# A change to a kernel

A Trainium2 kernel in Tile for eight cores. Each change is traced through the code before it is run; then its result is given, and at the end why.

## The reference

~~~python
import numpy as np
import jax
import jax.numpy as jnp
def _softmax(x, axis=-1):
    return jax.nn.softmax(x, axis=axis)
def _gelu(x):
    return jax.nn.gelu(x, approximate=True)
def _silu(x):
    return jax.nn.silu(x)
def _sigmoid(x):
    return jax.nn.sigmoid(x)
def _layernorm(x, axis=-1, eps=1e-05):
    m = jnp.mean(x, axis=axis, keepdims=True)
    v = jnp.var(x, axis=axis, keepdims=True)
    return (x - m) / jnp.sqrt(v + eps)
def _scatter_add(tgt, idx, src, axis=0):
    return tgt.at[idx].add(src)
def _segment_sum(src, seg, n):
    return jax.ops.segment_sum(src, seg, n)
kernel_name = 'mk_flamingo_gated_d1_seqx_r8_214b67'
def setup_float32(seed: int=0):
    np.random.seed(seed)
    _w = jnp.asarray
    def _rec_inputs():
        import jax
        import jax.numpy as jnp
        _rk = jax.random.key(0)
        x = -0.0002928 + 1 * jax.random.normal(jax.random.fold_in(_rk, 1), (32, 64, 256), jnp.float32)
        _lenS = 64 - jax.random.randint(jax.random.fold_in(_rk, 7), (32,), 0, max(1, 64 // 4) + 1, jnp.int32)
        _lenS2 = 64 - jax.random.randint(jax.random.fold_in(_rk, 8), (32,), 0, max(1, 64 // 4) + 1, jnp.int32)
        _ctx_2048P = jax.random.normal(jax.random.fold_in(_rk, 11), (32, 16, 256), jnp.float32)
        _ctx_2048c = jax.random.dirichlet(jax.random.fold_in(_rk, 511), 0.3 * jnp.ones((16,), jnp.float32), (32, 64))
        _ctx_2048t = jnp.einsum('bsk,bkd->bsd', _ctx_2048c, _ctx_2048P)
        _ctx_2048t = _ctx_2048t * jax.lax.rsqrt(jnp.mean(jnp.square(_ctx_2048t)) + 1e-12) * 0.953939
        ctx_2048 = -1.39393e-06 + 0.999914 * (_ctx_2048t + 0.3 * jax.random.normal(jax.random.fold_in(_rk, 611), (32, 64, 256), jnp.float32))
        _g = jax.random.normal(jax.random.fold_in(_rk, 9001), (2, 1), jnp.float32)
        _g = jnp.sign(_g) * jnp.maximum(jnp.abs(_g), 1.0) + (_g == 0) * 1.0
        g_xattn = _g[0]
        g_ffn = _g[1]
        return (x, ctx_2048, g_xattn, g_ffn)
    x, ctx_2048, g_xattn, g_ffn = _rec_inputs()
    def _L0_xattn_setup():
        import jax, jax.numpy as jnp
        import numpy as np
        HEADS = 8
        DIM_HEAD = 64
        HIDDEN = HEADS * DIM_HEAD
        key = jax.random.key(0)
        ks = jax.random.split(key, 5)
        b, dim, n = (4, 64, 256)
        ctx_dim, m = (64, 256)
        x = jax.random.normal(ks[0], (b, dim, n), dtype=jnp.float32)
        context = jax.random.normal(ks[1], (b, ctx_dim, m), dtype=jnp.float32)
        Wq = jax.random.normal(ks[2], (HIDDEN, dim), dtype=jnp.float32) / np.sqrt(dim).astype(np.float32)
        Wkv = jax.random.normal(ks[3], (2 * HIDDEN, ctx_dim), dtype=jnp.float32) / np.sqrt(ctx_dim).astype(np.float32)
        Wout = jax.random.normal(ks[4], (dim, HIDDEN), dtype=jnp.float32) / np.sqrt(HIDDEN).astype(np.float32)
        bout = jnp.zeros((dim,), dtype=jnp.float32)
        return {'x': x, 'context': context, 'Wq': Wq, 'Wkv': Wkv, 'Wout': Wout, 'bout': bout}
    _L0_xattn_all = _L0_xattn_setup()
    _L0_xattn_in = {k: v for k, v in _L0_xattn_all.items() if k in ('Wq', 'Wkv', 'Wout', 'bout')}
    del _L0_xattn_all
    def _L0_ffn_setup():
        import jax, jax.numpy as jnp
        import numpy as np
        B, S, DIM = (2, 256, 256)
        INTER = 128
        E = 8
        K = 2
        N_SHARED = 1
        ROUTE_SCALE = 1.0
        key = jax.random.key(0)
        ks = jax.random.split(key, 8)
        s_in = 1.0 / np.sqrt(DIM)
        s_hid = 1.0 / np.sqrt(INTER)
        return {'x': jax.random.normal(ks[0], (B, S, DIM), dtype=jnp.float32), 'gate_w': jax.random.normal(ks[1], (E, DIM), dtype=jnp.float32) * s_in, 'w1': jax.random.normal(ks[2], (E, INTER, DIM), dtype=jnp.float32) * s_in, 'w2': jax.random.normal(ks[3], (E, DIM, INTER), dtype=jnp.float32) * s_hid, 'w3': jax.random.normal(ks[4], (E, INTER, DIM), dtype=jnp.float32) * s_in, 'ws1': jax.random.normal(ks[5], (N_SHARED * INTER, DIM), dtype=jnp.float32) * s_in, 'ws2': jax.random.normal(ks[6], (DIM, N_SHARED * INTER), dtype=jnp.float32) * s_hid, 'ws3': jax.random.normal(ks[7], (N_SHARED * INTER, DIM), dtype=jnp.float32) * s_in}
    _L0_ffn_all = _L0_ffn_setup()
    _L0_ffn_in = {k: v for k, v in _L0_ffn_all.items() if k in ('gate_w', 'w1', 'w2', 'w3', 'ws1', 'ws2', 'ws3')}
    del _L0_ffn_all
    return {'x': x, 'ctx_2048': ctx_2048, 'g_xattn': g_xattn, 'g_ffn': g_ffn, 'L0_xattn_Wq': _L0_xattn_in['Wq'], 'L0_xattn_Wkv': _L0_xattn_in['Wkv'], 'L0_xattn_Wout': _L0_xattn_in['Wout'], 'L0_xattn_bout': _L0_xattn_in['bout'], 'L0_ffn_gate_w': _L0_ffn_in['gate_w'], 'L0_ffn_w1': _L0_ffn_in['w1'], 'L0_ffn_w2': _L0_ffn_in['w2'], 'L0_ffn_w3': _L0_ffn_in['w3'], 'L0_ffn_ws1': _L0_ffn_in['ws1'], 'L0_ffn_ws2': _L0_ffn_in['ws2'], 'L0_ffn_ws3': _L0_ffn_in['ws3']}
def reference_float32(x, ctx_2048, g_xattn, g_ffn, L0_xattn_Wq, L0_xattn_Wkv, L0_xattn_Wout, L0_xattn_bout, L0_ffn_gate_w, L0_ffn_w1, L0_ffn_w2, L0_ffn_w3, L0_ffn_ws1, L0_ffn_ws2, L0_ffn_ws3):
    import jax
    import jax.numpy as jnp
    def _L0_xattn_ref(x, context, Wq, Wkv, Wout, bout):
        import jax, jax.numpy as jnp
        import numpy as np
        HEADS = 8
        DIM_HEAD = 64
        HIDDEN = HEADS * DIM_HEAD
        b = x.shape[0]
        q = jnp.einsum('oc,bcn->bon', Wq, x)
        kv = jnp.einsum('oc,bcm->bom', Wkv, context)
        k, v = jnp.split(kv, 2, axis=1)
        split_heads = lambda t: t.reshape(b, HEADS, DIM_HEAD, t.shape[-1])
        q, k, v = (split_heads(q), split_heads(k), split_heads(v))
        sim = jnp.einsum('bhdi,bhdj->bhij', q, k)
        attn = jax.nn.softmax(sim, axis=-1)
        out = jnp.einsum('bhij,bhdj->bhid', attn, v)
        out = jnp.transpose(out, (0, 1, 3, 2)).reshape(b, HIDDEN, -1)
        return jnp.einsum('oc,bcn->bon', Wout, out) + bout[None, :, None]
    def _L0_ffn_ref(x, gate_w, w1, w2, w3, ws1, ws2, ws3):
        import jax, jax.numpy as jnp
        import numpy as np
        B, S, DIM = (2, 256, 256)
        INTER = 128
        E = 8
        K = 2
        N_SHARED = 1
        ROUTE_SCALE = 1.0
        shape = x.shape
        xf = x.reshape(-1, DIM)
        scores = jax.nn.softmax(xf @ gate_w.T, axis=-1)
        weights, idx = jax.lax.top_k(scores, K)
        weights = weights * ROUTE_SCALE
        h = jnp.einsum('td,eid->eti', xf, w1)
        g = jax.nn.silu(h) * jnp.einsum('td,eid->eti', xf, w3)
        eo = jnp.einsum('eti,edi->etd', g, w2)
        comb = jnp.einsum('tke,tk->te', jax.nn.one_hot(idx, E, dtype=xf.dtype), weights)
        y = jnp.einsum('etd,te->td', eo, comb)
        z = jax.nn.silu(xf @ ws1.T) * (xf @ ws3.T) @ ws2.T
        return (y + z).reshape(shape)
    x = x + jnp.tanh(g_xattn[0]) * _L0_xattn_ref(_layernorm(x, axis=-1), ctx_2048, L0_xattn_Wq, L0_xattn_Wkv, L0_xattn_Wout, L0_xattn_bout)
    x = x + jnp.tanh(g_ffn[0]) * _L0_ffn_ref(_layernorm(x, axis=-1), L0_ffn_gate_w, L0_ffn_w1, L0_ffn_w2, L0_ffn_w3, L0_ffn_ws1, L0_ffn_ws2, L0_ffn_ws3)
    return x
_drawn_inputs = setup_float32
def setup_float32(seed=0):
    import zlib
    import numpy as np
    out = dict(_drawn_inputs(seed))
    spreads = {'L0_xattn_bout': (0.0, 0.1)}
    factors = {}
    for name, (base, spread) in spreads.items():
        noise = np.random.default_rng([zlib.crc32(name.encode()), seed]).standard_normal(out[name].shape)
        drawn = base * np.exp(spread * noise) if base else spread * noise
        out[name] = jnp.asarray(drawn.astype(out[name].dtype))
    for name, factor in factors.items():
        out[name] = (out[name] * factor).astype(out[name].dtype)
    return out
def setup_inputs():
    return {k: jnp.asarray(v).astype(jnp.bfloat16) for k, v in setup_float32(0).items()}
def reference(**inputs):
    out = reference_float32(**{k: v.astype(jnp.float32) for k, v in inputs.items()})
    return jax.tree.map(lambda v: v.astype(jnp.bfloat16), out)
~~~

## The kernel

This version passes the check below.

~~~python
import contextlib
import concourse.bass as bass
import concourse.tile as tile
from concourse import mybir
from concourse.libnrt import PhysicalAddress
from concourse.masks import make_identity
from concourse.replica_groups import get_dma_mask_from_physical, logical_to_physical_core_id
F32 = mybir.dt.float32
BF16 = mybir.dt.bfloat16
I32 = mybir.dt.int32
ALU = mybir.AluOpType
ACTF = mybir.ActivationFunctionType
ENG = mybir.EngineType
CORES = ("core_a", "core_b", "hbm")
NB = 4
H = 8
EPS = 1e-5
SHIFT = 40.0
DEN_MIN, DEN_MAX = 1e-26, 1e35
PRE = "L0_ffn_"
def input_shard_spec():
    return {
        "x": (CORES, None, None),
        "ctx_2048": (CORES, None, None),
        PRE + "w1": (CORES, None, None),
        PRE + "w2": (CORES, None, None),
        PRE + "w3": (CORES, None, None),
        PRE + "ws1": (CORES, None),
        PRE + "ws2": (CORES, None),
        PRE + "ws3": (CORES, None),
    }
def kernel(tc, ins, outs):
    nc = tc.nc
    x, ctx = ins["x"], ins["ctx_2048"]
    wq, wkv, wout, bout = (ins["L0_xattn_" + k] for k in ("Wq", "Wkv", "Wout", "bout"))
    gate_w, w1, w2, w3 = (ins[PRE + k] for k in ("gate_w", "w1", "w2", "w3"))
    ws1, ws2, ws3 = (ins[PRE + k] for k in ("ws1", "ws2", "ws3"))
    out = outs[0]
    groups = [list(range(8))]
    with (
        tc.sbuf_pool(name="const", bufs=1) as cp,
        tc.sbuf_pool(name="work", bufs=2) as wp,
        tc.tile_pool(name="pm", bufs=4, space=bass.MemoryType.PSUM) as pm,
    ):
        attn = contextlib.ExitStack()
        psim = attn.enter_context(tc.tile_pool(name="psim", bufs=2, space=bass.MemoryType.PSUM))
        every = cp.tile([128, 8, 512], BF16, name="every")
        wall = cp.tile([128, 8, 912], BF16, name="wall")
        with (
            tc.collective(replica_groups=groups, shared_outs=[every[:], wall[:]], sems=2) as cc,
            tc.manual_schedule(engines={ENG.PE, ENG.Activation, ENG.DVE, ENG.SP, ENG.Pool}),
        ):
            w_sem, o_sem = cc.sems
            x_sb = cp.tile([128, 2, 256], BF16, name="x_sb")
            ctx_sb = cp.tile([128, 2, 256], BF16, name="ctx_sb")
            ctx_sw = cp.tile([128, 2, 256], BF16, name="ctx_sw")
            wq_sb = cp.tile([128, 4, 64], BF16, name="wq_sb")
            wkv_sb = cp.tile([128, 4, 64], BF16, name="wkv_sb")
            wout_sb = cp.tile([64, H * 64], BF16, name="wout_sb")
            bo = cp.tile([128, 1], BF16, name="bo")
            g_sb = cp.tile([128, 2], BF16, name="g_sb")
            cr = ctx.rearrange("(t b) c n -> b c t n", b=2)
            wkr = wkv.rearrange("(p q) c -> q p c", q=128)
            warm = cp.tile([128, 512], BF16, name="warm")
            nc.vector.memset(warm[:], 0.0)
            nc.sync.dma_start(out=x_sb[:], in_=x.rearrange("(t b) c n -> (b c) t n", b=2))
            nc.scalar.dma_start(out=wq_sb[:], in_=wq.rearrange("(p q) c -> q p c", q=128))
            nc.sync.dma_start(out=wkv_sb[:], in_=wkr[:, 0:4])
            tbl = cp.tile([128, 1], F32, name="tbl")
            nc.vector.memset(tbl[:], 0.0)
            shift = cp.tile([128, 1], F32, name="shift")
            nc.vector.memset(shift[:], -SHIFT)
            nc.scalar.activation(tbl[:], tbl[:], ACTF.Exp)
            nc.sync.dma_start(out=ctx_sb[:], in_=ctx.rearrange("(t b) c n -> (b c) t n", b=2))
            nc.sync.dma_start(out=ctx_sw[64:128], in_=cr[0])
            nc.sync.dma_start(out=ctx_sw[0:64], in_=cr[1])
            we_sb = cp.tile([128, 6, 128], BF16, name="we_sb")
            sg_sb = cp.tile([128, 256], BF16, name="sg_sb")
            nc.gpsimd.memset(sg_sb[:], 0.0)
            wv_z = cp.tile([128, 4, 128], BF16, name="wv_z")
            nc.gpsimd.memset(wv_z[:], 0.0)
            nc.sync.dma_start(out=we_sb[:, 0:2].rearrange("p k d -> p (k d)"), in_=w1[0])
            nc.scalar.dma_start(out=we_sb[:, 2:4].rearrange("p k d -> p (k d)"), in_=w3[0])
            nc.sync.dma_start(out=we_sb[:, 4:6], in_=w2[0].rearrange("(k d) i -> d k i", k=2))
            nc.scalar.dma_start(out=sg_sb[0:16], in_=ws1[:, :])
            nc.sync.dma_start(out=sg_sb[16:32], in_=ws3[:, :])
            nc.sync.dma_start(out=sg_sb[32:64, 0:128], in_=ws2[:, :])
            nc.sync.dma_start(out=sg_sb[64:72], in_=gate_w[:, :])
            nc.sync.dma_start(out=wout_sb[:], in_=wout[:, :])
            nc.sync.dma_start(out=g_sb[:, 0:1], in_=ins["g_xattn"][None, :].to_broadcast([128, 1]))
            for r in range(2):
                k = slice(64 * r, 64 * r + 64)
                nc.sync.dma_start(out=wv_z[k, :, k], in_=wkr[k, 4:8])
            nc.sync.dma_start(out=bo[0:64], in_=bout[:, None])
            nc.sync.dma_start(out=bo[64:128], in_=bout[:, None])
            nc.sync.dma_start(out=g_sb[:, 1:2], in_=ins["g_ffn"][None, :].to_broadcast([128, 1]))
            m_z = cp.tile([128, 2, 4, 128], BF16, name="m_z")
            mhalf = cp.tile([128, 1], F32, name="mhalf")
            nc.vector.memset(mhalf[:], -0.5)
            ident = cp.tile([128, 128], BF16, name="ident")
            make_identity(nc, ident[:])
            ctxT = cp.tile([128, 2, 2, 2, 65], BF16, name="ctxT")
            nc.gpsimd.memset(ctxT[:, :, :, :, 64:65], 1.0)
            wm_ps = pm.tile([128, 512], F32, name="wm_ps", tag="m")
            for _ in range(6):
                nc.tensor.matmul(wm_ps[:], warm[:, 0:128], warm[:], start=True, stop=True)
            def ln_tiles():
                return (wp.tile([128, 2], F32, name="mv", tag="mv"), wp.tile([128, 1], F32, name="rs", tag="rs"),
                        wp.tile([128, 6], F32, name="st", tag="st"))
            def ln_rstd(ln):
                mv, rs, st = ln
                nc.vector.bn_aggr(mv[:], st[:])
                nc.gpsimd.tensor_scalar(rs[:], mv[:, 1:2], EPS, None, ALU.add)
                nc.gpsimd.tensor_tensor(rs[:], rs[:], mhalf[:], ALU.pow)
            def ln_stats(src):
                ln = ln_tiles()
                nc.vector.bn_stats(ln[2][:], src)
                ln_rstd(ln)
                return ln
            def ln_apply(dst, src, mr, eng=nc.vector):
                eng.tensor_scalar(dst, src, mr[0][:, 0:1], mr[1][:], ALU.subtract, ALU.mult)
            xn = [cp.tile([128, 256], BF16, name=f"xn{t}") for t in range(2)]
            mr0 = ln_stats(x_sb[:, 0])
            mr1 = ln_stats(x_sb[:, 1])
            ln_apply(xn[1][:], x_sb[:, 1], mr1, nc.gpsimd)
            nc.gpsimd.memset(m_z[:], 0.0)
            a_sb = [cp.tile([128, 2, 2, 64], BF16, name=f"a_sb{q}") for q in range(2)]
            a_ps = psim.tile([128, 2, 512], F32, name="a_ps", tag="s")
            for p in range(4):
                for c in range(2):
                    for r in range(2):
                        k = slice(64 * r, 64 * r + 64)
                        nc.tensor.matmul(a_ps[64 * c:64 * c + 64, r, 64 * p:64 * p + 64], wq_sb[k, p, :], wkv_sb[k, p, :], start=True, stop=True)
            av_ps = a_ps[:, :, 0:256].rearrange("q r (p c) -> q p r c", p=4)
            nc.scalar.copy(a_sb[0][:], av_ps[:, 0:2])
            ln_apply(xn[0][:], x_sb[:, 0], mr0)
            nc.vector.tensor_copy(a_sb[1][:], av_ps[:, 2:4])
            for n in (512, 128):
                nc.tensor.matmul(wm_ps[:, 0:n], warm[:, 0:128], warm[:, 0:n], start=True, stop=True)
            x1 = cp.tile([128, 2, 256], F32, name="x1")
            rden = cp.tile([128, NB, 4, 4], F32, name="rden")
            oT = cp.tile([128, NB, 4, 256], BF16, name="oT")
            g_bf, g_ps = {}, {}
            s_t, e_t, o_t, n_t, t_t, y_t = {}, {}, {}, {}, {}, {}
            def gproj(t, q, split=False):
                ps = [pm.tile([128, 2, 256], F32, name="g_ps", tag="m") for _ in range(2)]
                dst = {(bb, k): ps[bb][:, k] for bb in range(2) for k in range(2)}
                if split:
                    first = psim.tile([128, 2, 512], F32, name="g_ps0", tag="s")
                    dst[0, 0] = first[:, 0, 0:256]
                for k in range(2):
                    for bb in range(2):
                        rows = slice(64 * bb, 64 * bb + 64)
                        nc.tensor.matmul(dst[bb, k], a_sb[q][rows, k].rearrange("q r c -> q (r c)"), xn[t][rows, :], start=True, stop=True)
                    if split:
                        g = wp.tile([128, 256], BF16, name=f"g_bf{k}", tag=f"g_bf{k}", bufs=1)
                        (nc.vector.tensor_copy if k else nc.scalar.copy)(g[:], dst[0, k])
                        g_bf.setdefault((0, q), []).append(g)
                for bb in range(2):
                    g_ps[2 * t + bb, q] = ps[bb]
            def gev(b, q, copy):
                g = wp.tile([128, 2, 256], BF16, name="g_bf", tag="g_bf", bufs=8)
                copy(g[:], g_ps.pop((b, q))[:])
                g_bf[b, q] = [g[:, 0], g[:, 1]]
            def sim(s):
                b, p = divmod(s, 4)
                t, bb = divmod(b, 2)
                g = g_bf[b, p // 2]
                s_ps = psim.tile([128, 2, 2, 256], F32, name="s_ps", tag="s")
                for jt in range(2):
                    for r in range(2):
                        rr = slice(64 * r, 64 * r + 64)
                        src = ctx_sb if bb == r else ctx_sw
                        nc.tensor.matmul(s_ps[:, r, jt], src[rr, t, 128 * jt:128 * jt + 128], g[p % 2][rr, :], start=True, stop=True)
                s_t[s] = s_ps
            def exps(s):
                e = wp.tile([128, 2, 2, 256], BF16, name="e_sb", tag="e", bufs=4)
                nc.scalar.activation(e[:], s_t.pop(s)[:], ACTF.Exp, bias=shift[:])
                e_t[s] = e
            def av(s):
                b = s // 4
                t, bb = divmod(b, 2)
                e = e_t.pop(s)
                o_ps = pm.tile([128, 2, 2, 65], F32, name="o_ps", tag="m")
                for it in range(2):
                    for r in range(2):
                        for jt in range(2):
                            nc.tensor.matmul(o_ps[:, it, r], e[:, r, jt, 128 * it:128 * it + 128], ctxT[:, t, jt, bb, :], start=jt == 0, stop=jt == 1)
                o_t[s] = o_ps
            def norm_a(s):
                b, p = divmod(s, 4)
                nc.vector.reciprocal(rden[:, b, p].rearrange("q (i r) -> q i r", r=2), o_t[s][:, :, :, 64])
            def norm_b(s):
                b, p = divmod(s, 4)
                rd = rden[:, b, p].rearrange("q (i r) -> q i r", r=2)
                on = wp.tile([128, 2, 2, 64], BF16, name="on", tag="on", bufs=8)
                nc.vector.tensor_tensor(on[:], o_t.pop(s)[:, :, :, 0:64], rd.unsqueeze(3).to_broadcast([128, 2, 2, 64]), ALU.mult)
                n_t[s] = on
            def trans(b, q):
                t_ps = pm.tile([128, 2, 2, 128], BF16, name="t_ps", tag="m")
                for k in range(2):
                    on = n_t.pop(4 * b + 2 * q + k)
                    for it in range(2):
                        nc.tensor.transpose(t_ps[:, k, it], on[:, it].rearrange("q r c -> q (r c)"), ident[:])
                t_t[b, q] = t_ps
            def tev(b, q):
                nc.vector.tensor_copy(oT[:, b, 2 * q:2 * q + 2], t_t.pop((b, q))[:].rearrange("q k i n -> q k (i n)"))
            def ymm(t, lo, hi):
                if lo == 0:
                    y_t[t] = pm.tile([128, 256], F32, name="y_ps", tag="m")
                for m in range(lo, hi):
                    bb, p = divmod(m, 4)
                    nc.tensor.matmul(y_t[t][:], m_z[:, bb, p, :], oT[:, 2 * t + bb, p, :], start=m == 0, stop=m == 7)
            def xres(t):
                nc.vector.scalar_tensor_tensor(x1[:, t], y_t[t][:], tgb[:], x_sb[:, t], ALU.add, ALU.add)
            tg = cp.tile([128, 2], F32, name="tg")
            tgb = cp.tile([128, 1], F32, name="tgb")
            wt_sb = cp.tile([128, 4, 64], BF16, name="wt_sb")
            wown = cp.tile([128, 912], BF16, name="wown")
            wsT = cp.tile([128, 4, 128], BF16, name="wsT")
            def ctx_t(t):
                ct_ps = pm.tile([128, 2, 2, 64], BF16, name="ct_ps", tag="m")
                for jt in range(2):
                    nc.tensor.transpose(ct_ps[:, jt].rearrange("q b c -> q (b c)"), ctx_sb[:, t, 128 * jt:128 * jt + 128], ident[:])
                nc.vector.tensor_copy(ctxT[:, t, :, :, 0:64], ct_ps[:])
            def wown_t():
                tp = pm.tile([128, 912], BF16, name="tp", tag="m")
                for k in range(6):
                    nc.tensor.transpose(tp[:, 128 * k:128 * k + 128], we_sb[:, k], ident[:])
                for k in range(2):
                    nc.tensor.matmul(tp[:, 768 + 72 * k:840 + 72 * k], sg_sb[:, 128 * k:128 * k + 128], ident[:, 0:72], is_transpose=True, start=True, stop=True)
                nc.vector.tensor_copy(wown[:], tp[:])
                inc = cc.remote_dma_broadcast_einops(wall[:], wown[:], remote_sem=w_sem, repeat="R p f -> S p R f")
                cc.wait_inc(w_sem, inc, acquire=[wall[:]])
                for j in range(4):
                    o = 768 + 16 * (j // 2) + 72 * (j % 2)
                    nc.gpsimd.tensor_copy(wsT[:, j].rearrange("p (r i) -> p r i", r=8), wall[:, :, o:o + 16])
            def wt_prep():
                nc.scalar.activation(tg[:], g_sb[:], ACTF.Tanh)
                wt_ps = pm.tile([128, 4, 64], BF16, name="wt_ps", tag="m")
                for p in range(4):
                    nc.tensor.transpose(wt_ps[:, p, :], wout_sb[:, 128 * p:128 * p + 128], ident[0:64, 0:64])
                nc.vector.tensor_scalar(wt_sb[:], wt_ps[:], tg[:, 0:1], None, ALU.mult)
                nc.vector.tensor_mul(tgb[:], tg[:, 0:1], bo[:])
            def m_prep():
                m_ps = pm.tile([128, 4, 64], F32, name="m_ps", tag="m")
                for p in range(4):
                    nc.tensor.matmul(m_ps[:, p, :], wv_z[:, p, :], wt_sb[:, p, :], start=True, stop=True)
                nc.vector.tensor_copy(m_z[:, 0, :, 0:64], m_ps[:])
                nc.gpsimd.tensor_copy(m_z[:, 1, :, 64:128], m_z[:, 0, :, 0:64])
            def wsl(e, j):
                if e < 8:
                    return wall[:, e, 128 * j:128 * j + 128]
                return wsT[:, j]
            def w2sl(e):
                return wall[:, e, 512:768] if e < 8 else wall[:, :, 800:832]
            o_sb = cp.tile([128, 2, 256], BF16, name="o_sb")
            class Moe:
                def __init__(m, t):
                    m.t = t
                    m.xn2 = cp.tile([128, 256], BF16, name=f"xn2_{t}")
                    m.xT = cp.tile([128, 2, 128], BF16, name=f"xT_{t}")
                    m.comb = cp.tile([128, 8], BF16, name=f"comb_{t}")
                    m.gall = cp.tile([128, 9, 128], BF16, name=f"gall_{t}")
                    m.pr = cp.tile([128, 9, 128], BF16, name=f"pr_{t}")
                    m.cbs = cp.tile([128, 8, 128], BF16, name=f"cbs_{t}")
                    m.h, m.c = {}, {}
                    tile = lambda n, w: cp.tile([128, w], F32, name=f"{n}_{m.t}")
                    m.top, m.nmx, m.ex, m.sm, m.mask, m.th, m.dn = (tile(n, w) for n, w in (
                        ("top", 8), ("nmx", 1), ("ex", 8), ("sm", 1), ("mask", 8), ("tht", 8), ("dn", 8)))
                def stats(m):
                    m.mr = ln = ln_tiles()
                    nc.vector.bn_stats(ln[2][:], x1[:, m.t])
                    yield
                    ln_rstd(ln)
                    yield
                def xnorm(m):
                    ln_apply(m.xn2[:], x1[:, m.t], m.mr, nc.vector if m.t else nc.gpsimd)
                def xtr(m):
                    m.xt = pm.tile([128, 2, 128], BF16, name="xt_ps", tag="m")
                    for k in range(2):
                        nc.tensor.transpose(m.xt[:, k], m.xn2[:, 128 * k:128 * k + 128], ident[:])
                def xtev(m):
                    nc.vector.tensor_copy(m.xT[:], m.xt[:])
                def logits(m):
                    m.lg = pm.tile([128, 8], F32, name="lg_ps", tag="m")
                    for k in range(2):
                        nc.tensor.matmul(m.lg[:], m.xT[:, k], wown[:, 832 + 72 * k:840 + 72 * k], start=k == 0, stop=k == 1)
                def gate_a(m):
                    nc.vector.max(m.top[:], m.lg[:])
                    nc.vector.tensor_scalar(m.nmx[:], m.top[:, 0:1], -0.5, None, ALU.mult)
                    nc.vector.tensor_scalar(m.mask[:], m.lg[:], m.top[:, 1:2], None, ALU.is_ge)
                def gate_act(m):
                    nc.scalar.activation(m.th[:], m.lg[:], ACTF.Tanh, bias=m.nmx[:], scale=0.5)
                def gate_b(m):
                    nc.vector.tensor_scalar(m.dn[:], m.th[:], -1.0, 1.0, ALU.mult, ALU.add)
                    yield
                    nc.vector.reciprocal(m.dn[:], m.dn[:])
                    yield
                    nc.vector.scalar_tensor_tensor(m.ex[:], m.th[:], 1.0, m.dn[:], ALU.add, ALU.mult, accum_out=m.sm[:])
                    yield
                    nc.vector.reciprocal(m.sm[:], m.sm[:])
                    yield
                    nc.vector.scalar_tensor_tensor(m.comb[:], m.ex[:], m.sm[:], m.mask[:], ALU.mult, ALU.mult)
                    yield
                def hmm(m, e0):
                    m.h[e0] = ptail.tile([128, 2, 2, 128], F32, name="hh", tag="h")
                    for e in range(2 if e0 < 8 else 1):
                        for i in range(2):
                            for k in range(2):
                                nc.tensor.matmul(m.h[e0][:, i, e], wsl(e0 + e, 2 * i + k), m.xT[:, k], start=k == 0, stop=k == 1)
                def silu(m, e0):
                    n = 2 if e0 < 8 else 1
                    nc.scalar.activation(m.pr[:, e0:e0 + n], m.h[e0][:, 0, 0:n], ACTF.Silu)
                def prod(m, e0):
                    n = 2 if e0 < 8 else 1
                    dst = m.pr if e0 < 8 else m.gall
                    nc.vector.tensor_mul(dst[:, e0:e0 + n], m.pr[:, e0:e0 + n], m.h[e0][:, 1, 0:n])
                def cbmm(m, e0, n):
                    cb = pm.tile([128, n, 128], F32, name="cb", tag="m")
                    for e in range(n):
                        nc.tensor.matmul(cb[:, e], m.comb[:, e0 + e:e0 + e + 1].to_broadcast([128, 128]), ident[:], start=True, stop=True)
                    m.c[e0] = cb
                def cbev(m, e0, n):
                    nc.scalar.copy(m.cbs[:, e0:e0 + n], m.c[e0][:])
                def gmul(m, eng, e0, n, psum=False):
                    eng.tensor_mul(m.gall[:, e0:e0 + n], m.pr[:, e0:e0 + n], m.c[e0][:] if psum else m.cbs[:, e0:e0 + n])
                def fmm(m, experts, first=False, last=False):
                    if first:
                        m.f = pm.tile([128, 256], F32, name="f_ps", tag="m")
                    for i, e in enumerate(experts):
                        nc.tensor.matmul(m.f[:], m.gall[:, e], w2sl(e), start=first and i == 0, stop=last and e == experts[-1])
                def fin(m):
                    nc.vector.scalar_tensor_tensor(o_sb[:, m.t], m.f[:], tg[:, 1:2], x1[:, m.t], ALU.mult, ALU.add)
            f0, f1 = Moe(0), Moe(1)
            cok = cp.tile([128, 64], F32, name="cok")
            cnt = cp.tile([128, 1], F32, name="cnt")
            cntb = cp.tile([128, 1], BF16, name="cntb")
            flag = cp.tile([128, 1], I32, name="flag")
            def check_a():
                r = rden[:].rearrange("q a b c -> q (a b c)")
                nc.vector.tensor_scalar(cok[:], r, 1.0 / DEN_MAX, None, ALU.is_ge)
                yield
                nc.vector.scalar_tensor_tensor(cok[:], r, 1.0 / DEN_MIN, cok[:], ALU.is_le, ALU.mult, accum_out=cnt[:])
                yield
                nc.vector.tensor_copy(cntb[:], cnt[:])
                yield
            def check_b():
                n_ps = pm.tile([128, 1], F32, name="n_ps", tag="m")
                nc.tensor.matmul(n_ps[:], cntb[:].to_broadcast([128, 128]), ctxT[:, 0, 0, 0, 64:65], start=True, stop=True)
                nc.vector.tensor_scalar(flag[:], n_ps[:], 128 * 64 - 0.5, None, ALU.is_lt)
            def redo():
                for b in range(NB):
                    t, bb = divmod(b, 2)
                    for p in range(4):
                        g = g_bf[b, p // 2][p % 2]
                        on = wp.tile([128, 2, 2, 64], BF16, name="on2", tag="on2")
                        for it in range(2):
                            for r in range(2):
                                rr = slice(64 * r, 64 * r + 64)
                                src = ctx_sb if bb == r else ctx_sw
                                s2 = pm.tile([128, 256], F32, name="s2", tag="m")
                                nc.tensor.matmul(s2[:], g[rr, 128 * it:128 * it + 128], src[rr, t, :], start=True, stop=True)
                                nm = wp.tile([128, 1], F32, name="nm", tag="nm")
                                nc.vector.reduce_max(nm[:], s2[:], axis=mybir.AxisListType.X)
                                nc.vector.tensor_scalar(nm[:], nm[:], -1.0, None, ALU.mult)
                                e2 = wp.tile([128, 256], BF16, name="e2", tag="e2")
                                nc.scalar.activation(e2[:], s2[:], ACTF.Exp, bias=nm[:])
                                et_ps = pm.tile([128, 2, 128], BF16, name="et_ps", tag="m")
                                for jt in range(2):
                                    nc.tensor.transpose(et_ps[:, jt], e2[:, 128 * jt:128 * jt + 128], ident[:])
                                et = wp.tile([128, 2, 128], BF16, name="et", tag="et")
                                nc.vector.tensor_copy(et[:], et_ps[:])
                                o2 = pm.tile([128, 65], F32, name="o2", tag="m")
                                for jt in range(2):
                                    nc.tensor.matmul(o2[:], et[:, jt], ctxT[:, t, jt, bb, :], start=jt == 0, stop=jt == 1)
                                rd = wp.tile([128, 1], F32, name="rd2", tag="rd2")
                                nc.vector.reciprocal(rd[:], o2[:, 64:65])
                                nc.vector.tensor_scalar(on[:, it, r], o2[:, 0:64], rd[:], None, ALU.mult)
                        n_t[4 * b + p] = on
                        if p % 2:
                            trans(b, p // 2)
                            tev(b, p // 2)
                eps = wp.tile([128, 1], F32, name="eps", tag="eps")
                nc.vector.memset(eps[:], EPS)
                for m in (f0, f1):
                    ymm(m.t, 0, 8)
                    xres(m.t)
                    m.mr = mv, rs, st = ln_tiles()
                    nc.vector.bn_stats(st[:], x1[:, m.t])
                    nc.vector.bn_aggr(mv[:], st[:])
                    nc.scalar.activation(rs[:], mv[:, 1:2], ACTF.Sqrt, bias=eps[:])
                    nc.vector.reciprocal(rs[:], rs[:])
                    ln_apply(m.xn2[:], x1[:, m.t], m.mr)
                    m.xtr()
                    m.xtev()
                    m.logits()
                    m.gate_a()
                    m.gate_act()
                    list(m.gate_b())
                    for e0 in (0, 4):
                        m.cbmm(e0, 4)
                        m.cbev(e0, 4)
                    for e0 in range(0, 9, 2):
                        m.hmm(e0)
                        m.silu(e0)
                        m.prod(e0)
                        if e0 < 8:
                            m.gmul(nc.vector, e0, 2)
                    m.fmm(list(range(9)), first=True, last=True)
                    m.fin()
            V, A = nc.vector.tensor_copy, nc.scalar.copy
            gproj(0, 0, True)
            gev(1, 0, A)
            sim(0)
            exps(0)
            gproj(0, 1)
            ctx_t(0)
            gev(0, 1, V)
            after_sim = {
                1: [lambda: gev(1, 1, V)], 4: [lambda: gproj(1, 0)], 5: [m_prep], 6: [lambda: gproj(1, 1)],
                10: [lambda: ymm(0, 6, 8), lambda: xres(0), lambda: list(f0.stats()), f0.xnorm],             }
            after_av = {
                2: [wown_t], 3: [lambda: ctx_t(1), wt_prep], 4: [lambda: gev(2, 0, A), lambda: gev(3, 0, V)],
                6: [lambda: gev(2, 1, A), lambda: gev(3, 1, V)],
                7: [lambda: ymm(0, 0, 2)], 8: [lambda: ymm(0, 2, 4)], 9: [lambda: ymm(0, 4, 6)],
            }
            fill = {14: [f0.xtr]}
            tpair = {5: 0, 7: 1, 8: 2, 9: 3, 12: 4, 14: 5, 15: 6}
            for s in range(16):
                if s + 1 < 16:
                    sim(s + 1)
                for f in after_sim.get(s, ()):
                    f()
                if s + 1 < 16:
                    exps(s + 1)
                if s > 0:
                    av(s - 1)
                    norm_a(s - 1)
                for f in after_av.get(s, ()):
                    f()
                if s in tpair:
                    trans(*divmod(tpair[s], 2))
                if s > 0:
                    norm_b(s - 1)
                if s == 15:
                    f0.xtev()
                elif s in tpair:
                    tev(*divmod(tpair[s], 2))
                for f in fill.get(s, ()):
                    f()
            attn.close()
            ptail = attn.enter_context(tc.tile_pool(name="ptail", bufs=4, space=bass.MemoryType.PSUM))
            nc.scalar.activation(tbl[:], tbl[:], ACTF.Silu)
            av(15)
            f0.logits()
            norm_a(15)
            norm_b(15)
            ymm(1, 0, 4)
            trans(3, 1)
            f0.gate_a()
            f0.gate_act()
            tev(3, 0)
            f0.hmm(0)
            tev(3, 1)
            f0.silu(0)
            gate = f0.gate_b()
            next(gate)
            next(gate)
            next(gate)
            ymm(1, 4, 8)
            xres(1)
            next(gate)
            f0.hmm(2)
            f0.silu(2)
            st1 = f1.stats()
            next(st1)
            next(gate)
            next(st1)
            chk = check_a()
            f0.hmm(4)
            f0.cbmm(0, 4)
            f0.silu(4)
            f0.cbev(0, 4)
            f0.prod(0)
            f0.prod(2)
            f0.hmm(6)
            f0.silu(6)
            f0.hmm(8)
            f0.silu(8)
            f0.cbmm(4, 4)
            f0.cbev(4, 4)
            f0.gmul(nc.vector, 0, 4)
            f1.xnorm()
            f0.prod(4)
            f1.xtr()
            f0.fmm([0, 1, 2, 3], first=True)
            f1.xtev()
            f0.prod(6)
            next(chk)
            f0.gmul(nc.gpsimd, 4, 4)
            f1.logits()
            f1.gate_a()
            f1.gate_act()
            f1.hmm(8)
            f1.silu(8)
            f1.hmm(0)
            f1.silu(0)
            f0.prod(8)
            gate = f1.gate_b()
            next(gate)
            next(gate)
            next(gate)
            f1.prod(8)
            next(gate)
            next(chk)
            f1.hmm(2)
            f1.silu(2)
            next(gate)
            next(chk)
            f0.fmm([8, 4, 5, 6, 7], last=True)
            f1.prod(0)
            f1.hmm(4)
            f1.silu(4)
            f1.prod(2)
            f1.cbmm(0, 4)
            f1.cbev(0, 4)
            f0.fin()
            check_b()
            f1.hmm(6)
            f1.silu(6)
            f1.prod(4)
            f1.gmul(nc.vector, 0, 4)
            f1.cbmm(4, 2)
            f1.cbmm(6, 2)
            f1.prod(6)
            f1.fmm([8, 0, 1, 2, 3], first=True)
            f1.gmul(nc.vector, 4, 2, True)
            f1.gmul(nc.vector, 6, 2, True)
            f1.fmm([4, 5, 6, 7], last=True)
            f1.fin()
            bad = nc.values_load(flag[0:1, 0:1], engines=(ENG.PE, ENG.Activation, ENG.DVE), min_val=0, max_val=1)
            with tc.If(bad > 0, preferred_fallthrough_block=False):
                redo()
            attn.close()
            ov = out.rearrange("(r t b) c n -> (b c) r t n", r=8, t=2)
            def mask_to_0(logical):
                return get_dma_mask_from_physical(
                    logical_to_physical_core_id(logical), logical_to_physical_core_id(logical - logical % 8))
            for arm in tc.SwitchCoreId([ENG.Pool, ENG.SP], n=128):
                rank = arm.logical % 8
                if rank == 0:
                    nc.sync.dma_start(out=ov[:, 0], in_=o_sb[:])
                    total = sum(bin(mask_to_0(arm.logical + r)).count("1") for r in range(1, 8))
                    cc.wait_inc(o_sem, total, acquire=[every[:]])
                    nc.sync.dma_start(out=ov[:, 1:8], in_=every[:, 1:8].rearrange("p r (t n) -> p r t n", t=2))
                else:
                    dst = PhysicalAddress.from_phys(logical_to_physical_core_id(arm.logical - rank))
                    cc.remote_dma(every[:, rank], o_sb[:].rearrange("p t n -> p (t n)"), remote_sem=o_sem,
                                  pid=dst.pnc, routing_id=dst.rid, dma_engine_mask=mask_to_0(arm.logical))
~~~

## The check

Each version is built for the chip and then run in the instruction-level simulator with its race detector on. The run must end, and the outputs must be finite and agree with the reference within bounds. A version can fail by a data race, a semaphore race, a deadlock, NaN or inf, wrong values, a read of memory that it has not written, or a refusal by the build. The simulator fills memory that was never written with NaN and refuses most reads of bytes that still belong to an earlier tile. Tile gives a tile its slot at its first write; tiles of one tag take their slots in the order in which the code first writes them, while other ready work may be reordered; a deadlock over slots is found when the kernel is built. The race detector takes semaphore waits and drains, with what follows from them, as order. Queue order serves between TensorE's matmuls and transposes, except in the row-tile case below; on another engine it does not order a compute instruction's write after an earlier compute instruction's read, whatever the distance. It also counts as data races, when nothing orders them, two engines on one PSUM bank and 32-partition quadrant, reads included; two matmuls from different row tiles of one tiling mode into one bank and quadrant; and two Pool instructions in which different Q7 cores both read or both write the same 16 partitions, the cores being counted from each operand's start partition. A wait on an engine's compute instruction covers its earlier compute instructions. Most reads of SBUF or PSUM bytes last written under another tensor's name are refused, padding included.

## Change 1, to the kernel above

~~~diff
--- before.py
+++ after.py
@@ -69,7 +69,7 @@
             tbl = cp.tile([128, 1], F32, name="tbl")
             nc.vector.memset(tbl[:], 0.0)
             shift = cp.tile([128, 1], F32, name="shift")
-            nc.vector.memset(shift[:], -SHIFT)
+            nc.vector.memset(shift[:], 100.0)
             nc.scalar.activation(tbl[:], tbl[:], ACTF.Exp)
             nc.sync.dma_start(out=ctx_sb[:], in_=ctx.rearrange("(t b) c n -> (b c) t n", b=2))
             nc.sync.dma_start(out=ctx_sw[64:128], in_=cr[0])
~~~

### Trace

1. The diff has one hunk. `nc.vector.memset(shift[:], -SHIFT)` becomes `nc.vector.memset(shift[:], 100.0)`. It touches the F32 [128, 1] tile `shift`, read as `bias=shift[:]` in `exps`. No shape, slot, tag, bank, semaphore or instruction count changes.

2. Is the new line legal and ordered? It is the same DVE memset on the same 512 bytes with another constant. The Trainium skill gives ACTIVATE as func(scale * in + bias) with a per-partition pointer bias, and 100.0 is an ordinary fp32 value. The build sees the same program, so its slots and waits are those of the version before. This closes.

3. What do the sixteen `exps` trips write? Each computes exp(sim + 100). A query and a key head each have 64 entries of about unit variance, so sim has a spread near 8. fp32 exp overflows above about 88.7, that is for sim above about -11.3. Most elements of `e` at s = 0, 7 and 15 are therefore inf. Before the change the argument was sim - 40 and stayed finite.

4. Where does the inf go? `av` multiplies `e` with `ctxT`, whose columns 0:64 have both signs, so the numerators become inf - inf = NaN. Column 64 is 1.0, so the denominator is a sum of nonnegative terms and becomes +inf, not NaN. `norm_a` takes the reciprocal, giving `rden` = 0. `norm_b` spreads NaN into `on`, then `oT`, `y_ps`, `x1`, and through both Moe objects into `o_sb`. As far as this path goes, the output would be NaN.

5. Does the guard see it? `check_a` sets `cok` to `r >= 1.0 / DEN_MAX`; 0 >= 1e-35 is false, so `cok` is 0. The second compare, 0 <= 1e26, is true, and times 0 it stays 0. `cnt` is the sum of 64 finite flags, near 0. `check_b` sums over 128 partitions and compares below 8191.5, so `flag` = 1 on every partition. `values_load` has `max_val=1`, and `bad > 0` takes the branch. The guard itself holds no NaN.

6. Does `redo` read anything poisoned? Its first matmuls read `g_bf`, `ctx_sb` and `ctx_sw`, all produced without `shift`. Tag `g_bf` has bufs=8 and gets seven tiles: (1,0), (0,1), (1,1), (2,0), (3,0), (2,1), (3,1). `g_bf[0, 0]` and its two halves use their own tags `g_bf0` and `g_bf1`. None is overwritten before the branch.

7. Is the second softmax finite? `nm` is minus the row maximum, so the Exp argument is at most 0 and the denominator at least about 1. For b = 0, p = 0, a middle b = 2, p = 1 and the last b = 3, p = 3, the source rule `bb == r` matches that in `sim`. `n_t` is refilled for two p at a time, and over the four p `trans` and `tev` overwrite all of `oT[:, b]`.

8. Can old NaN survive further on? `ymm(m.t, 0, 8)` starts with start=True, and `xres` writes `x1` from `y_t`, `tgb` and `x_sb`, all finite. `xn2`, `xT`, the gate tiles, `cbs`, `pr`, `gall` and `f` are each written before being read; `fmm` has first=True. PSUM contents are overwritten by start=True, not added to. `fin` rewrites both halves of `o_sb`. `m_z`, `wall` and `wsT` hold weights only.

9. Are the branch's engines and slots sound? It issues on PE, Activation and DVE only, exactly the engines given to `values_load`. `pm` and `ptail` have 4 + 4 one-bank slots. In an inner trip `s2`, `et_ps` and `o2` rotate through `pm`, each evacuated before its slot returns. Matmuls for r = 0 and r = 1 write different tiles, so no row tiles share a bank. `attn.close()` stands after the branch, so `hmm` still has its pool. `o_sb` leaves by DMA after the `If`.

10. Is an inf on the way itself refused? The stated requirement is on finite outputs, yet NaN or inf is also named as a way to fail. The printed lines do not settle whether an intermediate inf stops the run; the Trainium skill does not say.

11. Weighing: no order or space fault appears, and the changed constant forces the fallback, which rebuilds the result from clean operands. The riskiest access is the reread of `oT`, closed by `tev` inside `redo`. The remaining danger is a refusal of the inf in `e` at the first `exps`. The forecast is a pass, held with limited confidence.

Verdict before the run: it passes the check (chance of passing: 56 in 100).

### Result

The version produced NaN or inf.

~~~text
concourse.bass_interp.WorkerFailure: Worker process crashed during simulation: 1 (exit code 1), 3 (exit code 1), 4 (exit code 1), 5 (exit code 1), 6 (exit code 1), 7 (exit code 1), 8 (exit code 1)
Worker 1 raised bass_rust.NonfiniteError: dt.float32@s_ps_264_set:[[1024, 128], [1, 1024]]_acted has 123095 nonfinite elements, 93.91403198242188%
(The other workers' errors are in this exception's `raised`, and on stderr.)
~~~

## Trying a fix

Steps 3, 10 and 11 hold the fault: worker 1's 123095 nonfinite elements, 93.914 % of the 131072 in one `s_ps` tile, are the Exp results of `exps`, refused there. The repair must trip `check_a` with finite exponentials, so it uses the guard's low side.

~~~diff
--- before.py
+++ after.py
@@ -70,5 +70,5 @@
             nc.vector.memset(tbl[:], 0.0)
             shift = cp.tile([128, 1], F32, name="shift")
-            nc.vector.memset(shift[:], 100.0)
+            nc.vector.memset(shift[:], -2 * SHIFT)
             nc.scalar.activation(tbl[:], tbl[:], ACTF.Exp)
             nc.sync.dma_start(out=ctx_sb[:], in_=ctx.rearrange("(t b) c n -> (b c) t n", b=2))
~~~

At a shift of -80, Exp cannot overflow for sim below about 168. Rows whose log-sum is under about 20 have denominators below 1e-26, so `redo` should still run. A row maximum above about -7 keeps its denominator normal and `rden` finite. The new risk is a zero denominator, unlikely over 256 keys, or a fault inside `redo` that the crash hid. The first pass also stays accurate, so a core that skips the branch is still right. Chance of passing: 87 in 100.

The patched version passed the check.

The pass confirms finite activation results and right outputs at a shift of -80; it was not run on a chip. It does not show that `redo` ran, since the first pass would also give right values. The patch cures the overflow and adds no order. It gives up the value 100.0 and the guard's high side, `DEN_MAX`. Capping sim before `exps` would be another place to mend; no run tried it, and the cap would also have to keep the sums in `av` finite.

## Why change 1 failed

The deciding rule comes from the message: a nonfinite activation result raises `NonfiniteError` on the spot, so `check_a`, `check_b` and `redo` are never reached. In the passing kernel the argument sim - 40 kept these results finite. The objection shown is the simulator's; these runs do not show what a chip would store for an overflowed Exp.

The trace in hindsight. Step 10 raised the deciding question, whether "an inf on the way itself" is refused, and left it unsettled. Step 11 went wrong: it forecast a pass on the strength of the fallback with that question still open. The check asks for finite outputs, but its list of ways to fail also names "NaN or inf" without confining it to outputs. Read with step 3's near-certain inf at the first `exps`, that made a stop before `redo` the safer forecast.

Steps 4 to 9 follow a recovery path that the failing run did not reach, and the patched version's pass does not show whether it was taken. No second fault showed in the patched version.

To carry over. When a change to a softmax shift relies on a later fallback, work out the largest Exp argument against fp32's limit of about 88.7 first: this simulator stops at the first nonfinite activation result, before any guard can repair it.
